# A change to a kernel

A Trainium2 kernel in raw Bass. Each change is traced through the code before it is run; then its result is given, and at the end why.

## The inputs

From the reference program:

~~~python
kernel_name = 'mk_dlrm_tower_d1_rec_r8_3ec779'
~~~

The reference program's inputs, by name, type and shape:

~~~text
dense_ctx: float32 [512, 16]
ids: int32 [512, 32]
tbl_0: float32 [12500, 128]
tbl_1: float32 [1250, 128]
tbl_2: float32 [12500, 128]
tbl_3: float32 [1000, 128]
tbl_4: float32 [125000, 128]
tbl_5: float32 [1250, 128]
tbl_6: float32 [1000, 128]
tbl_7: float32 [1000, 128]
tbl_8: float32 [1000, 128]
tbl_9: float32 [1000, 128]
tbl_10: float32 [1250, 128]
tbl_11: float32 [12500, 128]
tbl_12: float32 [12500, 128]
tbl_13: float32 [12500, 128]
tbl_14: float32 [1250, 128]
tbl_15: float32 [12500, 128]
tbl_16: float32 [12500, 128]
tbl_17: float32 [1250, 128]
tbl_18: float32 [1000, 128]
tbl_19: float32 [1000, 128]
tbl_20: float32 [1250, 128]
tbl_21: float32 [1250, 128]
tbl_22: float32 [12500, 128]
tbl_23: float32 [1250, 128]
tbl_24: float32 [1250, 128]
tbl_25: float32 [1000, 128]
tbl_26: float32 [1000, 128]
tbl_27: float32 [1250, 128]
tbl_28: float32 [1250, 128]
tbl_29: float32 [1000, 128]
tbl_30: float32 [1000, 128]
tbl_31: float32 [1250, 128]
W_top1: float32 [512, 512]
b_top1: float32 [512]
W_top2: float32 [512, 256]
b_top2: float32 [256]
W_top3: float32 [256, 1]
~~~

## The kernel

This version passes the check below.

~~~python
import concourse.bass as bass
from concourse import mybir
from contextlib import ExitStack
BATCH = 512
DIM = 128
DENSE = 16
P = 128
TILES = BATCH // P
QUADRANTS = 4
HID1, HID2 = 512, 256
H1B, H2B = HID1 // P, HID2 // P
QUADS = P // QUADRANTS
GQ = 8
GROUNDS = QUADS // GQ
TGROUP = 4
SELECT_ROWS = 1000
def transpose_groups(features, limit):
    groups = []
    for f in features:
        if groups and groups[-1][-1] == f - 1 and len(groups[-1]) < limit:
            groups[-1].append(f)
        else:
            groups.append([f])
    return groups
def dlrm_tower(nc, dense, ids, tables, w1, b1, w2, b2, w3, y):
    fp32 = mybir.dt.float32
    fp32r = mybir.dt.float32r
    i32 = mybir.dt.int32
    ACT = mybir.ActivationFunctionType
    ALU = mybir.AluOpType
    F = len(tables)
    CHUNKS = F // QUADRANTS
    selected = [f for f in range(F) if tables[f].shape[0] <= SELECT_ROWS]
    gathered = [f for f in range(F) if f not in selected]
    S, G = len(selected), len(gathered)
    ROWS_PER_P = 8
    SP_ = SELECT_ROWS // ROWS_PER_P
    for f in selected:
        assert tables[f].shape[0] == SP_ * ROWS_PER_P
    groups = transpose_groups(gathered, TGROUP)
    NG = len(groups)
    OH = 4
    ctx = ExitStack()
    with ctx:
        def sb(name, shape, dt=fp32):
            return ctx.enter_context(nc.sbuf_tensor(name, shape, dt))
        def pb(name, shape):
            return ctx.enter_context(nc.psum_tensor(name, shape, fp32))
        def sem(name):
            return ctx.enter_context(nc.semaphore(name))
        idx = sb("idx", [P, TILES, F], i32)
        idf = sb("idf", [P, TILES, F], fp32r)
        emb = sb("emb", [P, TILES, G, DIM])
        embT = sb("embT", [P, BATCH, F])
        ident = sb("ident", [P, P])
        identr = sb("identr", [P, P], fp32r)
        first_row = sb("first_row", [P, 1])
        table = sb("table", [P, 3, ROWS_PER_P, DIM])
        hi = sb("hi", [P, 2, ROWS_PER_P, DIM], fp32r)
        lo = sb("lo", [P, 2, ROWS_PER_P, DIM], fp32r)
        idb = sb("idb", [P, 2, BATCH])
        onehot = sb("onehot", [P, OH, BATCH], fp32r)
        den = sb("den", [P, TILES, DENSE])
        w1s = sb("w1s", [P, CHUNKS, HID1])
        w2s = sb("w2s", [P, H1B, HID2])
        w3s = sb("w3s", [P, H2B])
        b1s = sb("b1s", [P, H1B])
        b2s = sb("b2s", [P, H2B])
        zT = sb("zT", [P, 2, CHUNKS, P])
        h1 = sb("h1", [P, 2, H1B, P])
        h2 = sb("h2", [P, 2, H2B, P])
        ys = sb("ys", [1, BATCH])
        tp = [pb(f"tp{i}", [P, TGROUP, P]) for i in range(2)]
        gram = [pb(f"gram{i}", [P, GQ, P]) for i in range(2)]
        mlp = [pb(f"mlp{i}", [P, 4, P]) for i in range(2)]
        sel_ps = [gram[0][:, 4 * i:4 * i + 4, :].rearrange("p a b -> p (a b)") for i in range(2)]
        idb_ps = [gram[1][:, 4 * i:4 * i + 4, :].rearrange("p a b -> p (a b)") for i in range(2)]
        idx_in = sem("idx_in")
        rows_in = [[sem(f"rows_in_{t}_{g}") for g in range(NG)] for t in range(TILES)]
        table_in = [sem(f"table_in_{i}") for i in range(3)]
        ident_zero = sem("ident_zero")
        ident_ready = sem("ident_ready")
        first_ready = sem("first_ready")
        identr_ready = sem("identr_ready")
        idf_ready = sem("idf_ready")
        w1_zero = sem("w1_zero")
        w1_in = sem("w1_in")
        w_in = sem("w_in")
        den_in = sem("den_in")
        z_zero = sem("z_zero")
        hi_ready = sem("hi_ready")
        lo_ready = sem("lo_ready")
        idb_full = sem("idb_full")
        idb_ready = sem("idb_ready")
        onehot_ready = sem("onehot_ready")
        onehot_used = sem("onehot_used")
        sel_full = sem("sel_full")
        sel_out = sem("sel_out")
        tp_full = sem("tp_full")
        tp_out = sem("tp_out")
        denT_full = sem("denT_full")
        denT_out = sem("denT_out")
        gram_full = sem("gram_full")
        gram_dve_out = sem("gram_dve_out")
        gram_act_out = sem("gram_act_out")
        l1_full = sem("l1_full")
        l1_out = sem("l1_out")
        l2_full = sem("l2_full")
        l2_out = sem("l2_out")
        l3_full = sem("l3_full")
        l3_out = sem("l3_out")
        y_out = sem("y_out")
        block = ctx.enter_context(nc.Block())
        @block.sync
        def _(sp):
            sp.dma_start(idx[:, :, :], ids.rearrange("(t p) f -> p t f", p=P)).then_inc(idx_in, 16)
            for x in range(S):
                if x >= 3:
                    sp.wait_ge(hi_ready, x - 2)
                    sp.wait_ge(lo_ready, x - 2)
                sp.dma_start(table[0:SP_, x % 3, :, :],
                             tables[selected[x]].rearrange("(p c) d -> p c d", c=ROWS_PER_P)
                             ).then_inc(table_in[x % 3], 16)
                if x == 2:
                    sp.dma_start(den[:, :, :], dense.rearrange("(t p) f -> p t f", p=P)).then_inc(den_in, 16)
            sp.wait_ge(w1_zero, 1)
            row = 0
            for f in range(F - 1):
                j, c = f // CHUNKS, f % CHUNKS
                n = F - 1 - f
                sp.dma_start(w1s[32 * j + f + 1:32 * j + F, c, :], w1[row:row + n, :]).then_inc(w1_in, 16)
                row += n
            sp.dma_start(w1s[96:96 + DENSE, CHUNKS - 1, :], w1[row:row + DENSE, :]).then_inc(w1_in, 16)
            sp.dma_start(w2s[:, :, :], w2.rearrange("(k p) n -> p k n", p=P)).then_inc(w_in, 16)
            with nc.allow_non_contiguous_dma(reason="short vectors"):
                sp.dma_start(w3s[:, :], w3.rearrange("(k p) o -> p (k o)", p=P)).then_inc(w_in, 16)
                sp.dma_start(b1s[:, :], b1.rearrange("(k p) -> p k", p=P)).then_inc(w_in, 16)
                sp.dma_start(b2s[:, :], b2.rearrange("(k p) -> p k", p=P)).then_inc(w_in, 16)
            sp.wait_ge(l3_out, TILES)
            sp.dma_start(y.rearrange("b o -> o b"), ys[:, :]).then_inc(y_out, 16)
            sp.wait_ge(y_out, 16)
        @block.gpsimd
        def _(pool):
            pool.memset(ident[:, :], 0.0).then_inc(ident_zero, 1)
            pool.wait_ge(ident_zero, 1)
            pool.affine_select(out=ident[:, :], in_=ident[:, :], compare_op=ALU.not_equal, fill=1.0,
                               base=0, pattern=[[-1, P]], channel_multiplier=1).then_inc(ident_ready, 1)
            pool.iota(first_row[:, :], pattern=[[0, 1]], base=0, channel_multiplier=-ROWS_PER_P,
                      allow_small_or_imprecise_dtypes=True).then_inc(first_ready, 1)
            pool.wait_ge(idx_in, 16)
            for t in range(TILES):
                for g in range(NG):
                    for f in groups[g]:
                        pool.indirect_dma_start(emb[:, t, gathered.index(f), :], None, tables[f][:, :],
                                                bass.IndirectOffsetOnAxis(idx[:, t, f:f + 1], 0)
                                                ).then_inc(rows_in[t][g], 16)
        def gram_copy(engine, copy, t, r, quadrants, done):
            n = t * GROUNDS + r
            engine.wait_ge(gram_full, n + 1)
            if t >= 2:
                engine.wait_ge(l1_full, 2 * (t - 1))
            src = gram[n % 2]
            dst = zT[:, t % 2, :, :].rearrange("p c (q s) -> p s q c", s=QUADRANTS)
            for s in quadrants:
                for j in range(QUADRANTS):
                    m = CHUNKS if j < QUADRANTS - 1 else CHUNKS - 1
                    c0 = 32 * s + CHUNKS * j
                    last = copy(dst[32 * j:32 * j + 32, s, GQ * r:GQ * (r + 1), 0:m],
                                src[32 * s:32 * s + 32, :, c0:c0 + m])
            last.then_inc(done, 1)
        @block.vector
        def _(dve):
            dve.wait_ge(idx_in, 16)
            nc.vector.tensor_copy(idf[:, :, :], idx[:, :, :]).then_inc(idf_ready, 1)
            dve.wait_ge(ident_ready, 1)
            nc.vector.tensor_copy(identr[:, :], ident[:, :]).then_inc(identr_ready, 1)
            for x in range(S):
                dve.wait_ge(hi_ready, x + 1)
                if x >= 2:
                    dve.wait_ge(sel_full, x - 1)
                nc.vector.tensor_tensor(lo[0:SP_, x % 2, :, :], table[0:SP_, x % 3, :, :],
                                        hi[0:SP_, x % 2, :, :].bitcast(fp32), ALU.subtract).then_inc(lo_ready, 1)
                dve.wait_ge(idb_ready, x + 1)
                for c in range(ROWS_PER_P):
                    k = x * ROWS_PER_P + c
                    if k >= OH:
                        dve.wait_ge(onehot_used, k - OH + 1)
                    nc.vector.tensor_scalar(onehot[0:SP_, k % OH, :], idb[0:SP_, x % 2, :], float(c), None,
                                            ALU.is_equal).then_inc(onehot_ready, 1)
                if x == 1:
                    nc.vector.memset(w1s[:, :, :], 0.0).then_inc(w1_zero, 1)
                    nc.vector.memset(zT[96:128, :, CHUNKS - 1, :], 0.0).then_inc(z_zero, 1)
            for t in range(TILES):
                dve.wait_ge(denT_full, t + 1)
                if t == 0:
                    dve.wait_ge(z_zero, 1)
                if t >= 2:
                    dve.wait_ge(l1_full, 2 * (t - 1))
                nc.vector.tensor_copy(zT[96:96 + DENSE, t % 2, CHUNKS - 1, :], mlp[1][0:DENSE, 3, :]).then_inc(denT_out, 1)
                for r in range(GROUNDS):
                    gram_copy(dve, nc.vector.tensor_copy, t, r, (0, 1), gram_dve_out)
                if t == 0:
                    dve.wait_ge(w_in, 64)
                for hb in range(H1B):
                    dve.wait_ge(l1_full, 2 * t + hb // 2 + 1)
                    nc.vector.tensor_scalar(h1[:, t % 2, hb, :], mlp[hb // 2][:, hb % 2, :], b1s[:, hb:hb + 1], 0.0,
                                            ALU.add, ALU.max).then_inc(l1_out, 1)
                for ob in range(H2B):
                    dve.wait_ge(l2_full, H2B * t + ob + 1)
                    nc.vector.tensor_scalar(h2[:, t % 2, ob, :], mlp[ob][:, 2, :], b2s[:, ob:ob + 1], 0.0,
                                            ALU.add, ALU.max).then_inc(l2_out, 1)
                dve.wait_ge(l3_full, t + 1)
                nc.vector.tensor_copy(ys[0:1, t * P:(t + 1) * P], mlp[0][0:1, 3, :]).then_inc(l3_out, 1)
        def turns(x):
            return [x - 1] if 1 <= x <= NG else []
        @block.scalar
        def _(act):
            def tp_copy(t, g):
                act.wait_ge(tp_full, t * NG + g + 1)
                n, f = len(groups[g]), groups[g][0]
                nc.scalar.copy(embT[:, t * P:(t + 1) * P, f:f + n],
                               tp[g % 2][:, 0:n, :].rearrange("p f b -> p b f")).then_inc(tp_out, 1)
            def split_hi(x):
                act.wait_ge(table_in[x % 3], 16 * (x // 3 + 1))
                if x >= 2:
                    act.wait_ge(sel_full, x - 1)
                nc.scalar.copy(hi[0:SP_, x % 2, :, :], table[0:SP_, x % 3, :, :]).then_inc(hi_ready, 1)
            def spread_ids(x):
                act.wait_ge(idb_full, x + 1)
                if x >= 2:
                    act.wait_ge(onehot_ready, ROWS_PER_P * (x - 1))
                nc.scalar.activation(idb[:, x % 2, :], idb_ps[x % 2], ACT.Identity,
                                     bias=first_row[:, 0:1]).then_inc(idb_ready, 1)
            act.wait_ge(first_ready, 1)
            spread_ids(0)
            split_hi(0)
            for x in range(S):
                if x + 1 < S:
                    spread_ids(x + 1)
                    split_hi(x + 1)
                for g in turns(x):
                    tp_copy(0, g)
                act.wait_ge(sel_full, x + 1)
                nc.scalar.copy(embT[:, :, selected[x]], sel_ps[x % 2]).then_inc(sel_out, 1)
            for t in range(TILES):
                for r in range(GROUNDS):
                    gram_copy(act, nc.scalar.copy, t, r, (2, 3), gram_act_out)
                if t + 1 < TILES:
                    for g in range(NG):
                        tp_copy(t + 1, g)
        @block.tensor
        def _(pe):
            def transposes(t, g):
                pe.wait_ge(rows_in[t][g], 16 * len(groups[g]))
                k = t * NG + g
                if k >= 2:
                    pe.wait_ge(tp_out, k - 1)
                for i, f in enumerate(groups[g]):
                    last = nc.tensor.transpose(tp[g % 2][:, i, :], emb[:, t, gathered.index(f), :], ident[:, :])
                last.then_inc(tp_full, 1)
            def broadcast_ids(x):
                if x >= 2:
                    pe.wait_ge(idb_ready, x - 1)
                for t in range(TILES):
                    last = nc.tensor.matmul(idb_ps[x % 2][:, t * P:(t + 1) * P],
                                            idf[:, t, selected[x]:selected[x] + 1].broadcast_to([P, P]),
                                            identr[:, :], start=True, stop=True)
                last.then_inc(idb_full, 1)
            pe.wait_ge(ident_ready, 1)
            pe.wait_ge(identr_ready, 1)
            pe.wait_ge(idf_ready, 1)
            broadcast_ids(0)
            for x in range(S):
                if x + 1 < S:
                    broadcast_ids(x + 1)
                pe.wait_ge(hi_ready, x + 1)
                pe.wait_ge(lo_ready, x + 1)
                if x >= 2:
                    pe.wait_ge(sel_out, x - 1)
                for c in range(ROWS_PER_P):
                    k = x * ROWS_PER_P + c
                    pe.wait_ge(onehot_ready, k + 1)
                    nc.tensor.matmul(sel_ps[x % 2], hi[0:SP_, x % 2, c, :], onehot[0:SP_, k % OH, :],
                                     start=(c == 0), stop=False)
                    last = nc.tensor.matmul(sel_ps[x % 2], lo[0:SP_, x % 2, c, :], onehot[0:SP_, k % OH, :],
                                            start=False, stop=(c == ROWS_PER_P - 1))
                    last.then_inc(onehot_used, 1)
                pe.wait_ge(onehot_used, k + 1)
                pe.sem_inc(sel_full, 1)
                for g in turns(x):
                    transposes(0, g)
            for t in range(TILES):
                if t == 0:
                    pe.wait_ge(den_in, 16)
                if t >= 1:
                    pe.wait_ge(l3_out, t)
                nc.tensor.transpose(mlp[1][0:DENSE, 3, :], den[:, t, :], ident[:, :]).then_inc(denT_full, 1)
                pe.wait_ge(tp_out, (t + 1) * NG)
                pe.wait_ge(sel_out, S)
                for r in range(GROUNDS):
                    n = t * GROUNDS + r
                    if n >= 2:
                        pe.wait_ge(gram_dve_out, n - 1)
                        pe.wait_ge(gram_act_out, n - 1)
                    for i in range(GQ):
                        b = t * P + QUADRANTS * (GQ * r + i)
                        quad = embT[:, b:b + QUADRANTS, :].rearrange("p s f -> p (s f)")
                        last = nc.tensor.matmul(gram[n % 2][:, i, :], quad, quad, start=True, stop=True)
                    last.then_inc(gram_full, 1)
                if t == 0:
                    pe.wait_ge(w1_in, 16 * F)
                    pe.wait_ge(w_in, 64)
                pe.wait_ge(denT_out, t + 1)
                pe.wait_ge(gram_dve_out, (t + 1) * GROUNDS)
                pe.wait_ge(gram_act_out, (t + 1) * GROUNDS)
                if t >= 1:
                    pe.wait_ge(l1_out, H1B * t)
                for hb in range(H1B):
                    for c in range(CHUNKS):
                        last = nc.tensor.matmul(mlp[hb // 2][:, hb % 2, :], w1s[:, c, hb * P:(hb + 1) * P], zT[:, t % 2, c, :],
                                                start=(c == 0), stop=(c == CHUNKS - 1))
                    if hb % 2:
                        last.then_inc(l1_full, 1)
                for ob in range(H2B):
                    for hb in range(H1B):
                        if ob == 0:
                            pe.wait_ge(l1_out, H1B * t + max(hb + 1, 2))
                        last = nc.tensor.matmul(mlp[ob][:, 2, :], w2s[:, hb, ob * P:(ob + 1) * P], h1[:, t % 2, hb, :],
                                                start=(hb == 0), stop=(hb == H1B - 1))
                    last.then_inc(l2_full, 1)
                for ob in range(H2B):
                    pe.wait_ge(l2_out, H2B * t + ob + 1)
                    last = nc.tensor.matmul(mlp[0][0:1, 3, :], w3s[:, ob:ob + 1], h2[:, t % 2, ob, :],
                                            start=(ob == 0), stop=(ob == H2B - 1))
                last.then_inc(l3_full, 1)
                if t + 1 < TILES:
                    for g in range(NG):
                        transposes(t + 1, g)
_INS = (['dense_ctx', 'ids'] + [f'tbl_{f}' for f in range(32)]
        + ['W_top1', 'b_top1', 'W_top2', 'b_top2', 'W_top3'])
def kernel(**inputs):
    import numpy as _np
    import concourse.bacc as _bacc
    from concourse import mybir as _mybir
    from concourse.bass_utils import run_bass_kernel_spmd as _run
    nc = _bacc.Bacc("TRN2", target_bir_lowering=False, num_devices=1)
    arrays, args = {}, {}
    for name in _INS:
        a = _np.ascontiguousarray(inputs[name])
        arrays[f"in_{name}"] = a
        args[name] = nc.dram_tensor(f"in_{name}", a.shape, _mybir.dt.from_np(a.dtype), kind="ExternalInput").ap()
    y = nc.dram_tensor("out_y", (BATCH, 1), _mybir.dt.float32, kind="ExternalOutput").ap()
    dlrm_tower(nc, args['dense_ctx'], args['ids'], [args[f'tbl_{f}'] for f in range(32)],
               args['W_top1'], args['b_top1'], args['W_top2'], args['b_top2'], args['W_top3'], y)
    r = _run(nc, [arrays], core_ids=[0])
    return r.results[0]["out_y"]
~~~

## The check

Each version is built for the chip and then run in the instruction-level simulator with its race detector on. The run must end, and the outputs must be finite and agree with the reference within bounds. A version can fail by a data race, a semaphore race, a deadlock, NaN or inf, wrong values, a read of memory that it has not written, or a refusal by the build. The simulator fills memory that was never written with NaN and refuses most reads of bytes that still belong to an earlier tile.

## Change 1, to the kernel above

~~~diff
--- before.py
+++ after.py
@@ -13,33 +13,50 @@
 GQ = 8
 GROUNDS = QUADS // GQ
 TGROUP = 4
+HALF = 16
 SELECT_ROWS = 1000
-def transpose_groups(features, limit):
-    groups = []
+MOST_SELECTED = 11
+def feature_runs(features):
+    runs = []
     for f in features:
-        if groups and groups[-1][-1] == f - 1 and len(groups[-1]) < limit:
-            groups[-1].append(f)
+        if runs and runs[-1][-1] == f - 1 and len(runs[-1]) < TGROUP:
+            runs[-1].append(f)
         else:
-            groups.append([f])
-    return groups
+            runs.append([f])
+    return runs
+def pair_row(a, b):
+    return a * (2 * NF - a - 1) // 2 + b - a - 1
+NF = 2 * HALF
+SLOTS = HALF // QUADRANTS
+def w1_pieces():
+    pieces = []
+    for m in range(HALF):
+        j, c = m // SLOTS, m % SLOTS
+        pieces.append((32 * j + m + 1, c, pair_row(m, m + 1), HALF - 1))
+        if m < HALF - 1:
+            pieces.append((32 * j + HALF + m + 1, c, pair_row(HALF + m, HALF + m + 1), HALF - 1 - m))
+        for k in range(j, QUADRANTS):
+            first = c if k == j else 0
+            pieces.append((32 * k + m, first, pair_row(m, HALF + SLOTS * k + first), -(SLOTS - first)))
+    return pieces
 def dlrm_tower(nc, dense, ids, tables, w1, b1, w2, b2, w3, y):
     fp32 = mybir.dt.float32
     fp32r = mybir.dt.float32r
     i32 = mybir.dt.int32
     ACT = mybir.ActivationFunctionType
     ALU = mybir.AluOpType
-    F = len(tables)
-    CHUNKS = F // QUADRANTS
-    selected = [f for f in range(F) if tables[f].shape[0] <= SELECT_ROWS]
-    gathered = [f for f in range(F) if f not in selected]
+    selected = [f for f in range(NF) if tables[f].shape[0] == SELECT_ROWS][:MOST_SELECTED]
+    gathered = [f for f in range(NF) if f not in selected]
     S, G = len(selected), len(gathered)
-    ROWS_PER_P = 8
-    SP_ = SELECT_ROWS // ROWS_PER_P
-    for f in selected:
-        assert tables[f].shape[0] == SP_ * ROWS_PER_P
-    groups = transpose_groups(gathered, TGROUP)
-    NG = len(groups)
+    RP = 8
+    RH = RP // 2
+    TPART = SELECT_ROWS // RP
+    assert TPART * RP == SELECT_ROWS and TPART <= P
+    runs = feature_runs(gathered)
+    NR = len(runs)
     OH = 4
+    TB = 3
+    pieces = w1_pieces()
     ctx = ExitStack()
     with ctx:
         def sb(name, shape, dt=fp32):
@@ -48,25 +65,31 @@
             return ctx.enter_context(nc.psum_tensor(name, shape, fp32))
         def sem(name):
             return ctx.enter_context(nc.semaphore(name))
-        idx = sb("idx", [P, TILES, F], i32)
-        idf = sb("idf", [P, TILES, F], fp32r)
+        idx = sb("idx", [P, TILES, NF], i32)
+        idf = sb("idf", [P, TILES, NF])
+        idT = sb("idT", [P, BATCH], fp32r)
         emb = sb("emb", [P, TILES, G, DIM])
-        embT = sb("embT", [P, BATCH, F])
+        embT = sb("embT", [P, BATCH, NF])
         ident = sb("ident", [P, P])
         identr = sb("identr", [P, P], fp32r)
+        zeros = sb("zeros", [P, 1])
         first_row = sb("first_row", [P, 1])
-        table = sb("table", [P, 3, ROWS_PER_P, DIM])
-        hi = sb("hi", [P, 2, ROWS_PER_P, DIM], fp32r)
-        lo = sb("lo", [P, 2, ROWS_PER_P, DIM], fp32r)
+        gap = sb("gap", [P, HALF], i32)
+        above = sb("above", [P, HALF], i32)
+        mask = sb("mask", [P, HALF], i32)
+        table = sb("table", [P, TB, RP, DIM])
+        hi = sb("hi", [P, 2, RP, DIM], fp32r)
+        lo = sb("lo", [P, 2, RP, DIM], fp32r)
         idb = sb("idb", [P, 2, BATCH])
         onehot = sb("onehot", [P, OH, BATCH], fp32r)
         den = sb("den", [P, TILES, DENSE])
-        w1s = sb("w1s", [P, CHUNKS, HID1])
+        denT = sb("denT", [P, BATCH])
+        w1s = sb("w1s", [P, SLOTS + 1, HID1])
         w2s = sb("w2s", [P, H1B, HID2])
         w3s = sb("w3s", [P, H2B])
         b1s = sb("b1s", [P, H1B])
         b2s = sb("b2s", [P, H2B])
-        zT = sb("zT", [P, 2, CHUNKS, P])
+        zT = sb("zT", [P, 2, SLOTS, P])
         h1 = sb("h1", [P, 2, H1B, P])
         h2 = sb("h2", [P, 2, H2B, P])
         ys = sb("ys", [1, BATCH])
@@ -76,31 +99,39 @@
         sel_ps = [gram[0][:, 4 * i:4 * i + 4, :].rearrange("p a b -> p (a b)") for i in range(2)]
         idb_ps = [gram[1][:, 4 * i:4 * i + 4, :].rearrange("p a b -> p (a b)") for i in range(2)]
         idx_in = sem("idx_in")
-        rows_in = [[sem(f"rows_in_{t}_{g}") for g in range(NG)] for t in range(TILES)]
-        table_in = [sem(f"table_in_{i}") for i in range(3)]
+        rows_in = [[sem(f"rows_in_{t}_{g}") for g in range(NR)] for t in range(TILES)]
+        table_in = [[sem(f"table_in_{i}_{h}") for h in range(2)] for i in range(TB)]
+        zeros_ready = sem("zeros_ready")
         ident_zero = sem("ident_zero")
         ident_ready = sem("ident_ready")
         first_ready = sem("first_ready")
+        gap_ready = sem("gap_ready")
+        above_ready = sem("above_ready")
+        mask_ready = sem("mask_ready")
         identr_ready = sem("identr_ready")
         idf_ready = sem("idf_ready")
-        w1_zero = sem("w1_zero")
+        idT_zero = sem("idT_zero")
+        idT_full = sem("idT_full")
+        idT_ready = sem("idT_ready")
+        denT_zero = sem("denT_zero")
+        denT_full = sem("denT_full")
+        denT_ready = sem("denT_ready")
+        w1_zero_act = sem("w1_zero_act")
+        w1_zero_dve = sem("w1_zero_dve")
         w1_in = sem("w1_in")
         w_in = sem("w_in")
         den_in = sem("den_in")
-        z_zero = sem("z_zero")
         hi_ready = sem("hi_ready")
         lo_ready = sem("lo_ready")
         idb_full = sem("idb_full")
         idb_ready = sem("idb_ready")
         onehot_ready = sem("onehot_ready")
         onehot_used = sem("onehot_used")
-        sel_full = sem("sel_full")
         sel_out = sem("sel_out")
         tp_full = sem("tp_full")
         tp_out = sem("tp_out")
-        denT_full = sem("denT_full")
-        denT_out = sem("denT_out")
         gram_full = sem("gram_full")
+        gram_merged = sem("gram_merged")
         gram_dve_out = sem("gram_dve_out")
         gram_act_out = sem("gram_act_out")
         l1_full = sem("l1_full")
@@ -113,24 +144,33 @@
         block = ctx.enter_context(nc.Block())
         @block.sync
         def _(sp):
+            def load_w1(piece):
+                p, c, row, n = piece
+                if n > 0:
+                    dst, src = w1s[p:p + n, c, :], w1[row:row + n, :]
+                else:
+                    dst, src = w1s[p:p + 1, c:c - n, :], w1[row:row - n, :].rearrange("(a k) n -> a k n", a=1)
+                sp.dma_start(dst, src).then_inc(w1_in, 16)
             sp.dma_start(idx[:, :, :], ids.rearrange("(t p) f -> p t f", p=P)).then_inc(idx_in, 16)
+            per_turn = -(-len(pieces) // (S - TB))
             for x in range(S):
-                if x >= 3:
-                    sp.wait_ge(hi_ready, x - 2)
-                    sp.wait_ge(lo_ready, x - 2)
-                sp.dma_start(table[0:SP_, x % 3, :, :],
-                             tables[selected[x]].rearrange("(p c) d -> p c d", c=ROWS_PER_P)
-                             ).then_inc(table_in[x % 3], 16)
-                if x == 2:
+                if x >= TB:
+                    sp.wait_ge(hi_ready, 2 * (x - TB + 1))
+                    sp.wait_ge(lo_ready, 2 * (x - TB + 1))
+                src = tables[selected[x]].rearrange("(p c) d -> p c d", c=RP)
+                for h in range(2):
+                    sp.dma_start(table[0:TPART, x % TB, RH * h:RH * (h + 1), :], src[:, RH * h:RH * (h + 1), :]
+                                 ).then_inc(table_in[x % TB][h], 16)
+                if x == 0:
                     sp.dma_start(den[:, :, :], dense.rearrange("(t p) f -> p t f", p=P)).then_inc(den_in, 16)
-            sp.wait_ge(w1_zero, 1)
-            row = 0
-            for f in range(F - 1):
-                j, c = f // CHUNKS, f % CHUNKS
-                n = F - 1 - f
-                sp.dma_start(w1s[32 * j + f + 1:32 * j + F, c, :], w1[row:row + n, :]).then_inc(w1_in, 16)
-                row += n
-            sp.dma_start(w1s[96:96 + DENSE, CHUNKS - 1, :], w1[row:row + DENSE, :]).then_inc(w1_in, 16)
+                if x == TB:
+                    sp.wait_ge(w1_zero_act, 1)
+                    sp.wait_ge(w1_zero_dve, 1)
+                    row = pair_row(NF - 2, NF - 1) + 1
+                    sp.dma_start(w1s[0:DENSE, SLOTS, :], w1[row:row + DENSE, :]).then_inc(w1_in, 16)
+                if x >= TB:
+                    for piece in pieces[per_turn * (x - TB):per_turn * (x - TB + 1)]:
+                        load_w1(piece)
             sp.dma_start(w2s[:, :, :], w2.rearrange("(k p) n -> p k n", p=P)).then_inc(w_in, 16)
             with nc.allow_non_contiguous_dma(reason="short vectors"):
                 sp.dma_start(w3s[:, :], w3.rearrange("(k p) o -> p (k o)", p=P)).then_inc(w_in, 16)
@@ -141,63 +181,88 @@
             sp.wait_ge(y_out, 16)
         @block.gpsimd
         def _(pool):
+            pool.memset(zeros[:, :], 0.0).then_inc(zeros_ready, 1)
             pool.memset(ident[:, :], 0.0).then_inc(ident_zero, 1)
             pool.wait_ge(ident_zero, 1)
             pool.affine_select(out=ident[:, :], in_=ident[:, :], compare_op=ALU.not_equal, fill=1.0,
                                base=0, pattern=[[-1, P]], channel_multiplier=1).then_inc(ident_ready, 1)
-            pool.iota(first_row[:, :], pattern=[[0, 1]], base=0, channel_multiplier=-ROWS_PER_P,
+            pool.iota(first_row[:, :], pattern=[[0, 1]], base=0, channel_multiplier=-RP,
                       allow_small_or_imprecise_dtypes=True).then_inc(first_ready, 1)
+            pool.wait_ge(first_ready, 1)
+            for s in range(QUADRANTS):
+                if s >= 1:
+                    pool.wait_ge(gap_ready, s)
+                pool.iota(gap[32 * s:32 * s + 32, :], pattern=[[-1, HALF]], base=0,
+                          channel_multiplier=1).then_inc(gap_ready, 1)
             pool.wait_ge(idx_in, 16)
             for t in range(TILES):
-                for g in range(NG):
-                    for f in groups[g]:
+                for g in range(NR):
+                    for f in runs[g]:
                         pool.indirect_dma_start(emb[:, t, gathered.index(f), :], None, tables[f][:, :],
                                                 bass.IndirectOffsetOnAxis(idx[:, t, f:f + 1], 0)
                                                 ).then_inc(rows_in[t][g], 16)
         def gram_copy(engine, copy, t, r, quadrants, done):
-            n = t * GROUNDS + r
-            engine.wait_ge(gram_full, n + 1)
-            if t >= 2:
-                engine.wait_ge(l1_full, 2 * (t - 1))
-            src = gram[n % 2]
+            src = gram[(t * GROUNDS + r) % 2]
             dst = zT[:, t % 2, :, :].rearrange("p c (q s) -> p s q c", s=QUADRANTS)
             for s in quadrants:
                 for j in range(QUADRANTS):
-                    m = CHUNKS if j < QUADRANTS - 1 else CHUNKS - 1
-                    c0 = 32 * s + CHUNKS * j
-                    last = copy(dst[32 * j:32 * j + 32, s, GQ * r:GQ * (r + 1), 0:m],
-                                src[32 * s:32 * s + 32, :, c0:c0 + m])
+                    c0 = NF * s + HALF + SLOTS * j
+                    last = copy(dst[32 * j:32 * j + 32, s, GQ * r:GQ * (r + 1), :],
+                                src[32 * s:32 * s + 32, :, c0:c0 + SLOTS])
             last.then_inc(done, 1)
         @block.vector
         def _(dve):
+            nc.vector.memset(w1s[:, 0:2, :], 0.0).then_inc(w1_zero_dve, 1)
+            nc.vector.memset(idT[:, :].bitcast(fp32), 0.0).then_inc(idT_zero, 1)
             dve.wait_ge(idx_in, 16)
             nc.vector.tensor_copy(idf[:, :, :], idx[:, :, :]).then_inc(idf_ready, 1)
             dve.wait_ge(ident_ready, 1)
             nc.vector.tensor_copy(identr[:, :], ident[:, :]).then_inc(identr_ready, 1)
+            nc.vector.memset(denT[:, :], 0.0).then_inc(denT_zero, 1)
+            dve.wait_ge(gap_ready, QUADRANTS)
+            nc.vector.tensor_scalar(above[:, :], gap[:, :], 1.0, None, ALU.is_ge).then_inc(above_ready, 1)
+            dve.wait_ge(above_ready, 1)
+            nc.vector.scalar_tensor_tensor(out=mask[:, :], in0=gap[:, :], scalar=float(HALF - 1), in1=above[:, :],
+                                           op0=ALU.is_le, op1=ALU.mult).then_inc(mask_ready, 1)
+            def split_lo(x, h):
+                dve.wait_ge(hi_ready, 2 * x + h + 1)
+                if x >= 2:
+                    dve.wait_ge(onehot_used, RP * (x - 1))
+                part = slice(RH * h, RH * (h + 1))
+                nc.vector.tensor_tensor(lo[0:TPART, x % 2, part, :], table[0:TPART, x % TB, part, :],
+                                        hi[0:TPART, x % 2, part, :].bitcast(fp32), ALU.subtract
+                                        ).then_inc(lo_ready, 1)
+            def make_onehot(x, c):
+                k = x * RP + c
+                if k >= OH:
+                    dve.wait_ge(onehot_used, k - OH + 1)
+                nc.vector.tensor_scalar(onehot[0:TPART, k % OH, :], idb[0:TPART, x % 2, :], float(c), None,
+                                        ALU.is_equal).then_inc(onehot_ready, 1)
             for x in range(S):
-                dve.wait_ge(hi_ready, x + 1)
-                if x >= 2:
-                    dve.wait_ge(sel_full, x - 1)
-                nc.vector.tensor_tensor(lo[0:SP_, x % 2, :, :], table[0:SP_, x % 3, :, :],
-                                        hi[0:SP_, x % 2, :, :].bitcast(fp32), ALU.subtract).then_inc(lo_ready, 1)
+                split_lo(x, 0)
                 dve.wait_ge(idb_ready, x + 1)
-                for c in range(ROWS_PER_P):
-                    k = x * ROWS_PER_P + c
-                    if k >= OH:
-                        dve.wait_ge(onehot_used, k - OH + 1)
-                    nc.vector.tensor_scalar(onehot[0:SP_, k % OH, :], idb[0:SP_, x % 2, :], float(c), None,
-                                            ALU.is_equal).then_inc(onehot_ready, 1)
-                if x == 1:
-                    nc.vector.memset(w1s[:, :, :], 0.0).then_inc(w1_zero, 1)
-                    nc.vector.memset(zT[96:128, :, CHUNKS - 1, :], 0.0).then_inc(z_zero, 1)
-            for t in range(TILES):
-                dve.wait_ge(denT_full, t + 1)
-                if t == 0:
-                    dve.wait_ge(z_zero, 1)
-                if t >= 2:
-                    dve.wait_ge(l1_full, 2 * (t - 1))
-                nc.vector.tensor_copy(zT[96:96 + DENSE, t % 2, CHUNKS - 1, :], mlp[1][0:DENSE, 3, :]).then_inc(denT_out, 1)
+                for c in range(RH):
+                    make_onehot(x, c)
+                split_lo(x, 1)
+                for c in range(RH, RP):
+                    make_onehot(x, c)
+                if x == 0:
+                    dve.wait_ge(denT_full, 1)
+                    dve.wait_ge(denT_zero, 1)
+                    nc.vector.tensor_copy(denT[0:DENSE, :],
+                                          mlp[1][0:DENSE, :, :].rearrange("p a b -> p (a b)")).then_inc(denT_ready, 1)
+            dve.wait_ge(mask_ready, 1)
+            for t in range(TILES):
                 for r in range(GROUNDS):
+                    n = t * GROUNDS + r
+                    dve.wait_ge(gram_full, n + 1)
+                    blocks = gram[n % 2][:, :, :].rearrange("p q (s f) -> p (q s) f", s=QUADRANTS)
+                    nc.vector.copy_predicated(blocks[:, :, HALF:NF],
+                                              mask[:, :].unsqueeze(1).broadcast_to([P, GQ * QUADRANTS, HALF]),
+                                              blocks[:, :, 0:HALF]).then_inc(gram_merged, 1)
+                    dve.wait_ge(gram_merged, n + 1)
+                    if t >= 2:
+                        dve.wait_ge(l1_full, 2 * (t - 1))
                     gram_copy(dve, nc.vector.tensor_copy, t, r, (0, 1), gram_dve_out)
                 if t == 0:
                     dve.wait_ge(w_in, 64)
@@ -211,91 +276,112 @@
                                             ALU.add, ALU.max).then_inc(l2_out, 1)
                 dve.wait_ge(l3_full, t + 1)
                 nc.vector.tensor_copy(ys[0:1, t * P:(t + 1) * P], mlp[0][0:1, 3, :]).then_inc(l3_out, 1)
-        def turns(x):
-            return [x - 1] if 1 <= x <= NG else []
+        def early_runs(x):
+            return [x - 1] if 1 <= x <= NR else []
         @block.scalar
         def _(act):
             def tp_copy(t, g):
-                act.wait_ge(tp_full, t * NG + g + 1)
-                n, f = len(groups[g]), groups[g][0]
+                act.wait_ge(tp_full, t * NR + g + 1)
+                n, f = len(runs[g]), runs[g][0]
                 nc.scalar.copy(embT[:, t * P:(t + 1) * P, f:f + n],
                                tp[g % 2][:, 0:n, :].rearrange("p f b -> p b f")).then_inc(tp_out, 1)
-            def split_hi(x):
-                act.wait_ge(table_in[x % 3], 16 * (x // 3 + 1))
+            def split_hi(x, h):
+                act.wait_ge(table_in[x % TB][h], 16 * (x // TB + 1))
                 if x >= 2:
-                    act.wait_ge(sel_full, x - 1)
-                nc.scalar.copy(hi[0:SP_, x % 2, :, :], table[0:SP_, x % 3, :, :]).then_inc(hi_ready, 1)
+                    act.wait_ge(onehot_used, RP * (x - 1))
+                part = slice(RH * h, RH * (h + 1))
+                nc.scalar.copy(hi[0:TPART, x % 2, part, :], table[0:TPART, x % TB, part, :]).then_inc(hi_ready, 1)
             def spread_ids(x):
                 act.wait_ge(idb_full, x + 1)
                 if x >= 2:
-                    act.wait_ge(onehot_ready, ROWS_PER_P * (x - 1))
+                    act.wait_ge(onehot_ready, RP * (x - 1))
                 nc.scalar.activation(idb[:, x % 2, :], idb_ps[x % 2], ACT.Identity,
                                      bias=first_row[:, 0:1]).then_inc(idb_ready, 1)
+            act.wait_ge(zeros_ready, 1)
+            n = SLOTS - 1
+            nc.scalar.activation(w1s[:, 2:SLOTS + 1, :].rearrange("p c n -> p (c n)"),
+                                 zeros[:, 0:1].broadcast_to([P, n * HID1]), ACT.Identity).then_inc(w1_zero_act, 1)
+            split_hi(0, 0)
+            act.wait_ge(idT_zero, 1)
+            act.wait_ge(idT_full, 1)
+            nc.scalar.copy(idT[0:NF, :], mlp[0][0:NF, :, :].rearrange("p a b -> p (a b)")).then_inc(idT_ready, 1)
+            split_hi(0, 1)
             act.wait_ge(first_ready, 1)
             spread_ids(0)
-            split_hi(0)
             for x in range(S):
                 if x + 1 < S:
                     spread_ids(x + 1)
-                    split_hi(x + 1)
-                for g in turns(x):
+                    split_hi(x + 1, 0)
+                    split_hi(x + 1, 1)
+                for g in early_runs(x):
                     tp_copy(0, g)
-                act.wait_ge(sel_full, x + 1)
+                act.wait_ge(onehot_used, RP * (x + 1))
                 nc.scalar.copy(embT[:, :, selected[x]], sel_ps[x % 2]).then_inc(sel_out, 1)
             for t in range(TILES):
+                if t == 0:
+                    for g in range(S - 1, NR):
+                        tp_copy(0, g)
                 for r in range(GROUNDS):
+                    act.wait_ge(gram_merged, t * GROUNDS + r + 1)
+                    if t >= 2:
+                        act.wait_ge(l1_full, 2 * (t - 1))
                     gram_copy(act, nc.scalar.copy, t, r, (2, 3), gram_act_out)
                 if t + 1 < TILES:
-                    for g in range(NG):
+                    for g in range(NR):
                         tp_copy(t + 1, g)
         @block.tensor
         def _(pe):
             def transposes(t, g):
-                pe.wait_ge(rows_in[t][g], 16 * len(groups[g]))
-                k = t * NG + g
+                pe.wait_ge(rows_in[t][g], 16 * len(runs[g]))
+                k = t * NR + g
                 if k >= 2:
                     pe.wait_ge(tp_out, k - 1)
-                for i, f in enumerate(groups[g]):
+                for i, f in enumerate(runs[g]):
                     last = nc.tensor.transpose(tp[g % 2][:, i, :], emb[:, t, gathered.index(f), :], ident[:, :])
                 last.then_inc(tp_full, 1)
             def broadcast_ids(x):
                 if x >= 2:
                     pe.wait_ge(idb_ready, x - 1)
-                for t in range(TILES):
-                    last = nc.tensor.matmul(idb_ps[x % 2][:, t * P:(t + 1) * P],
-                                            idf[:, t, selected[x]:selected[x] + 1].broadcast_to([P, P]),
-                                            identr[:, :], start=True, stop=True)
-                last.then_inc(idb_full, 1)
+                f = selected[x]
+                nc.tensor.matmul(idb_ps[x % 2], identr[:, f:f + 1].broadcast_to([P, P]), idT[:, :],
+                                 start=True, stop=True).then_inc(idb_full, 1)
             pe.wait_ge(ident_ready, 1)
+            pe.wait_ge(idf_ready, 1)
+            for t in range(TILES):
+                last = nc.tensor.transpose(mlp[0][0:NF, t, :], idf[:, t, :], ident[:, :])
+            last.then_inc(idT_full, 1)
+            pe.wait_ge(den_in, 16)
+            for t in range(TILES):
+                last = nc.tensor.transpose(mlp[1][0:DENSE, t, :], den[:, t, :], ident[:, :])
+            last.then_inc(denT_full, 1)
             pe.wait_ge(identr_ready, 1)
-            pe.wait_ge(idf_ready, 1)
+            pe.wait_ge(idT_ready, 1)
             broadcast_ids(0)
             for x in range(S):
                 if x + 1 < S:
                     broadcast_ids(x + 1)
-                pe.wait_ge(hi_ready, x + 1)
-                pe.wait_ge(lo_ready, x + 1)
                 if x >= 2:
                     pe.wait_ge(sel_out, x - 1)
-                for c in range(ROWS_PER_P):
-                    k = x * ROWS_PER_P + c
+                for c in range(RP):
+                    k = x * RP + c
+                    if c % RH == 0:
+                        pe.wait_ge(hi_ready, 2 * x + c // RH + 1)
+                        pe.wait_ge(lo_ready, 2 * x + c // RH + 1)
                     pe.wait_ge(onehot_ready, k + 1)
-                    nc.tensor.matmul(sel_ps[x % 2], hi[0:SP_, x % 2, c, :], onehot[0:SP_, k % OH, :],
+                    nc.tensor.matmul(sel_ps[x % 2], hi[0:TPART, x % 2, c, :], onehot[0:TPART, k % OH, :],
                                      start=(c == 0), stop=False)
-                    last = nc.tensor.matmul(sel_ps[x % 2], lo[0:SP_, x % 2, c, :], onehot[0:SP_, k % OH, :],
-                                            start=False, stop=(c == ROWS_PER_P - 1))
-                    last.then_inc(onehot_used, 1)
-                pe.wait_ge(onehot_used, k + 1)
-                pe.sem_inc(sel_full, 1)
-                for g in turns(x):
+                    nc.tensor.matmul(sel_ps[x % 2], lo[0:TPART, x % 2, c, :], onehot[0:TPART, k % OH, :],
+                                     start=False, stop=(c == RP - 1)).then_inc(onehot_used, 1)
+                for g in early_runs(x):
                     transposes(0, g)
-            for t in range(TILES):
-                if t == 0:
-                    pe.wait_ge(den_in, 16)
-                if t >= 1:
-                    pe.wait_ge(l3_out, t)
-                nc.tensor.transpose(mlp[1][0:DENSE, 3, :], den[:, t, :], ident[:, :]).then_inc(denT_full, 1)
-                pe.wait_ge(tp_out, (t + 1) * NG)
+            for g in range(S - 1, NR):
+                transposes(0, g)
+            for t in range(TILES):
+                ahead = list(range(NR)) if t + 1 < TILES else []
+                def fill(n):
+                    for _ in range(min(n, len(ahead))):
+                        transposes(t + 1, ahead.pop(0))
+                pe.wait_ge(tp_out, (t + 1) * NR)
                 pe.wait_ge(sel_out, S)
                 for r in range(GROUNDS):
                     n = t * GROUNDS + r
@@ -307,20 +393,27 @@
                         quad = embT[:, b:b + QUADRANTS, :].rearrange("p s f -> p (s f)")
                         last = nc.tensor.matmul(gram[n % 2][:, i, :], quad, quad, start=True, stop=True)
                     last.then_inc(gram_full, 1)
+                fill(2)
                 if t == 0:
-                    pe.wait_ge(w1_in, 16 * F)
+                    pe.wait_ge(w1_in, 16 * (len(pieces) + 1))
                     pe.wait_ge(w_in, 64)
-                pe.wait_ge(denT_out, t + 1)
+                    pe.wait_ge(denT_ready, 1)
+                if t >= 1:
+                    pe.wait_ge(l3_out, t)
+                def layer1(hb, c, start):
+                    rhs = denT[:, t * P:(t + 1) * P] if c == SLOTS else zT[:, t % 2, c, :]
+                    return nc.tensor.matmul(mlp[hb // 2][:, hb % 2, :], w1s[:, c, hb * P:(hb + 1) * P], rhs,
+                                            start=start, stop=(c == SLOTS - 1), skip_group_check=True)
+                for hb in range(H1B):
+                    layer1(hb, SLOTS, hb % 2 == 0)
                 pe.wait_ge(gram_dve_out, (t + 1) * GROUNDS)
                 pe.wait_ge(gram_act_out, (t + 1) * GROUNDS)
-                if t >= 1:
-                    pe.wait_ge(l1_out, H1B * t)
                 for hb in range(H1B):
-                    for c in range(CHUNKS):
-                        last = nc.tensor.matmul(mlp[hb // 2][:, hb % 2, :], w1s[:, c, hb * P:(hb + 1) * P], zT[:, t % 2, c, :],
-                                                start=(c == 0), stop=(c == CHUNKS - 1))
+                    for c in range(SLOTS):
+                        last = layer1(hb, c, False)
                     if hb % 2:
                         last.then_inc(l1_full, 1)
+                        fill(2)
                 for ob in range(H2B):
                     for hb in range(H1B):
                         if ob == 0:
@@ -328,14 +421,12 @@
                         last = nc.tensor.matmul(mlp[ob][:, 2, :], w2s[:, hb, ob * P:(ob + 1) * P], h1[:, t % 2, hb, :],
                                                 start=(hb == 0), stop=(hb == H1B - 1))
                     last.then_inc(l2_full, 1)
+                fill(NR)
                 for ob in range(H2B):
                     pe.wait_ge(l2_out, H2B * t + ob + 1)
                     last = nc.tensor.matmul(mlp[0][0:1, 3, :], w3s[:, ob:ob + 1], h2[:, t % 2, ob, :],
                                             start=(ob == 0), stop=(ob == H2B - 1))
                 last.then_inc(l3_full, 1)
-                if t + 1 < TILES:
-                    for g in range(NG):
-                        transposes(t + 1, g)
 _INS = (['dense_ctx', 'ids'] + [f'tbl_{f}' for f in range(32)]
         + ['W_top1', 'b_top1', 'W_top2', 'b_top2', 'W_top3'])
 def kernel(**inputs):
~~~

### Trace

1. The diff in order.
- Constants and helpers: `transpose_groups` becomes `feature_runs`. `pair_row`, `w1_pieces`, `HALF=16`, `SLOTS=4` and a cap of 11 selected tables are added.
- Buffers: `idf` becomes fp32. `idT`, `denT`, `zeros`, `gap`, `above` and `mask` are new. `w1s` shrinks to 5 chunks and `zT` to 4.
- Semaphores: `table_in` is split by half. New, among others, are `idT_*`, `denT_zero`, `denT_ready`, `w1_zero_act`/`w1_zero_dve` and `gram_merged`; `sel_full` is removed.
- SP: half-table loads, with w1 pieces spread over the table turns.
- Pool: zeros and four `gap` iotas.
- Vector: memsets, the mask, half splits, and `copy_predicated` in PSUM.
- Scalar: zeros part of `w1s`, copies `idT`, and waits on `onehot_used`.
- Tensor: transposes ids and dense once, broadcasts through `identr`, issues the dense chunk of layer 1 first, and fills in transposes.

2. Does the new w1 layout cover each pair once? After the merge, column 16+f of partition p holds G(p,f) where 1 ≤ p−f ≤ 15, else G(p,16+f).
- Piece one: pairs (m, m+1..m+15), 15 rows at partitions 32j+m+1 onward; 16×15 = 240.
- Piece two: pairs inside the upper half. Partition 16+m+1 onward against column m has gap ≥ 17, so it is unmerged; 15+14+…+1 = 120.
- Piece three: pair (m,16+f) for f ≥ m, where the gap is ≤ 0; 16+…+1 = 136.

The total is 496 = 32·31/2. Pairs (m,16+f) with f<m have gap 16+f−m in 1..15 and lie in piece one. The leftover entry p=16+m, column m (gap 16) is a diagonal with zero weight. `pair_row` advances by one with b, so row runs are contiguous. The layout holds.

3. Piece count: 16+15+4·(4+3+2+1) = 71. With S=11, `per_turn` is ceil(71/8)=9, and 8 turns give 72 ≥ 71. The dense piece makes 72 DMAs, matching `16 * (len(pieces) + 1)`. That wait is for the total, so sharing `w1_in` is safe. Eleven of the printed tables have 1000 rows, so S is 11; S>3 is needed.

4. Is `w1s` zeroed before the DMAs? Vector writes chunks 0:2 and Scalar writes 2:5 (n=3, 1536 elements). SP waits for both at `x == TB`, ahead of every piece. `zeros` is guarded by `zeros_ready`.

5. Table ring. At x=3 SP waits `hi_ready` and `lo_ready` ≥ 2, both halves of table 0; at x=10 it waits 16, tables 0..7, freeing slot 10%3=1. Each `table_in[i][h]` has one DMA in flight. `hi` slot reuse at x=2 waits `onehot_used` 8, the last matmul of x=0. That increment sits on the `lo` matmul, and the Trainium skill's tensor-engine page says matmuls complete in program order, so the `hi` matmul is done too. It replaces `sel_full` with the same meaning.

6. Start-up order. Scalar: w1 zero, `split_hi(0,0)`, then `idT_full`. Tensor needs `idf_ready` and `den_in`, whose DMA is issued at x=0. `idT` is cleared by Vector, then rows 0:32 are overwritten after `idT_zero`; Tensor waits `idT_ready`. Vector at x=0 makes onehots 0..3, then `split_lo(0,1)` needs `hi_ready` 2, which Scalar issues before `spread_ids(0)`. Onehot 4 needs `onehot_used` 1, and the c=0 matmul needs only the first halves. No cycle. At x=1, `tp_copy(0,0)` waits on transposes issued after matmuls whose inputs Scalar has already produced. The last of `early_runs` is g=7, at x=8, and the tails from S−1=10 are empty on both engines, since NR is 8.

7. Is the id broadcast right? lhsT is column f of the identity repeated, K=128, giving row f of `idT` on all partitions. Rows 32:128 are zero, so no NaN enters. Output is 512 fp32, one bank. Large ids in other rows meet weight 0. Could the fp32 memset under a bitcast feed an fp32r matmul illegally? The Trainium skill does not say that the producer dtype is checked; zeros are exact in either reading, so values stand and only a build check remains as doubt.

8. `mlp` banks early. Scalar reads `mlp[0]` while Tensor transposes dense into `mlp[1]`. Layer 1 writes `mlp[0]` after `idT_ready` and `mlp[1]` after `denT_ready`. `denT` rows 16:128 come from the memset, and the copy waits `denT_zero`.

9. Mask: gap per quadrant is p−f; `above` is gap ≥ 1, then (gap ≤ 15)·above, each read guarded (`gap_ready` 4, `above_ready`, `mask_ready`). Is `copy_predicated` legal? Data is PSUM and mask SBUF, so there is one PSUM tensor input as the PSUM page requires; output is 4-byte. Columns 0:16 and 16:32 are disjoint. Vector writes both banks in all quadrants: could Scalar read at that time? Scalar waits `gram_merged` n+1, and merge n+1 hits the other `gram` buffer. Vector waits on its own increment. Subsequent copies use partitions 0-63 against 64-127, different quadrants.

10. `gram` reuse: n=2 waits both outs ≥ 1; n=15 waits 14, meaning n=13 was read. `zT` at t=2 waits `l1_full` 2, layer 1 of t=0, on both engines. First gram writes follow `sel_out` S; the `idb_ps` reads precede the last onehots through `idb_ready`.

11. Written-bits in layer 1. hb=0 has start and clears the bits over all of `mlp[0]`; hb=1 has no start, finds clear bits and overwrites. hb=2,3 do the same in `mlp[1]`. The four later chunks accumulate without start. Does anything start in those banks between? `fill` writes only `tp`; layer 2 starts after hb=3. Its `mlp[0]` write waits `l1_out` ≥ 4t+2 and its `mlp[1]` write follows ≥ 4t+4. For t≥1, `l3_out` t precedes the first dense matmul, covering the removed `l1_out` wait.

12. `fill`: if NR is odd, g=0 of the next tile reuses the buffer of the previous last run, and `tp_out` k−1 alone would not cover it. `pe.wait_ge(tp_out, (t + 1) * NR)` precedes every fill of that tile, which does. g=2 waits Scalar's copy of g=0, queued behind gram copies already awaited through `gram_act_out`; it needs no layer-1 result of this tile. On the last tile `ahead` is empty.

13. Space: with G=21, about 183 KB per partition, well under 208 KiB. PSUM is 2+4+2 = 8 banks, unchanged.

14. Forecast: no ordering or value fault was found. The riskiest new access is the in-place PSUM merge, closed by `act.wait_ge(gram_merged, t * GROUNDS + r + 1)`. What remains is a possible build objection to the bitcast memset or the predicated copy. A pass is expected.

Verdict before the run: it passes the check (chance of passing: 80 in 100).

### Result

The version passed the check.

## Why change 1 passed

A near version failed with a data race:

~~~text
RaceCondition: Serialization hazard (Pool instruction with Q7 core 2 writing SBUF partitions 32-47 then Pool instruction with Q7 core 0 writing SBUF partitions 32-47): the earlier instruction is Pool instruction #9 and engine Pool is only synchronized with Pool instructions through #6 when the current instruction issues; two Q7 cores both reading, or both writing, the same 16 SBUF partitions at the same time can corrupt data and hang the Pool engine (seen on trn2 hardware). Make the Pool engine wait for the earlier instruction's completion before it issues the current one.
Earlier instruction:
[cut]
~~~

From that version to this one:

~~~diff
--- before.py
+++ after.py
@@ -189,5 +189,8 @@
             pool.iota(first_row[:, :], pattern=[[0, 1]], base=0, channel_multiplier=-RP,
                       allow_small_or_imprecise_dtypes=True).then_inc(first_ready, 1)
+            pool.wait_ge(first_ready, 1)
             for s in range(QUADRANTS):
+                if s >= 1:
+                    pool.wait_ge(gap_ready, s)
                 pool.iota(gap[32 * s:32 * s + 32, :], pattern=[[-1, HALF]], base=0,
                           channel_multiplier=1).then_inc(gap_ready, 1)
~~~

The change adds Pool writes that do not start at partition 0: three of the four iotas on `gap[32 * s:32 * s + 32, :]`, those with s from 1 to 3. Pool cores are counted from an operand's start partition, so in the s=1 iota core 0 writes partitions 32-47. A full-height instruction from partition 0, such as the `first_row` iota, writes those partitions with core 2. Issue order does not hold core 0 back until core 2 has finished. The deciding rule, from the message, is that two cores must not both write the same 16 partitions at once; the GPSIMD page adds that consecutive Pool instructions are no barrier.

The near version had neither added wait. Its message shows exactly this: core 2, then core 0, on partitions 32-47. The earlier instruction is likely the `first_row` iota, since a gap iota of 32 partitions uses only cores 0 and 1.

`pool.wait_ge(first_ready, 1)` removes that overlap. It also covers `affine_select`, because each core runs its instructions in order. The `gap_ready` waits order the four iotas, which write disjoint partitions; whether the first wait alone suffices is not run.

In the earlier kernel every Pool compute instruction started at partition 0, so each core kept its own partitions. The pass is a simulator result.

On a chip. No chip run of this version is shown, and a pass in the simulator leaves that open.

The trace in hindsight. Recounted figures hold: 71 pieces plus 1 dense DMA, the eight-turn schedule, 182,760 bytes per partition at G=21, 8 PSUM banks. The trace never reached the risk the near version exposed: step 1 lists "four `gap` iotas", and step 9 checks only their reader through `gap_ready` 4, not their writes against earlier Pool instructions. Step 14 put the main risk on the PSUM merge. The pass settles, for the build, the doubts over the bitcast memset and the predicated copy. S=11 in steps 3 and 6 and G=21 in step 13 rest on the table row counts printed with the inputs.

To carry over. When a change adds a Pool compute instruction whose operand starts at another partition than its neighbours, work out which core writes each 16 partitions in both, and look for a wait on the earlier one's completion before the later one issues.
